# A change to a kernel

A Trainium2 kernel in raw Bass for eight cores. Each change is traced through the code before it is run; then its result is given, and at the end why.

## The inputs

From the reference program:

~~~python
kernel_name = 'mk_seq_preln_d1_jaxref_1024_bda8b1'
def setup_inputs(seed: int = 0):
    np.random.seed(seed)
    _w = jnp.asarray
    def _L0_attn_setup():
        import jax, jax.numpy as jnp
        import numpy as np
        N_HEADS = 1
        LATENT_DIM = 1024
        SCALE = 1.0 / float(np.sqrt(LATENT_DIM * N_HEADS))
        key = jax.random.key(seed)
        kx, kq, ko = jax.random.split(key, 3)
        B, S, D = (4, 4096, 1024)
        x = jax.random.normal(kx, (B, S, D), dtype=jnp.float32)
        w_qkv = jax.random.normal(kq, (3 * N_HEADS * (LATENT_DIM // N_HEADS), D), dtype=jnp.float32) * 0.02
        w_o = jax.random.normal(ko, (LATENT_DIM, N_HEADS * (LATENT_DIM // N_HEADS)), dtype=jnp.float32) * 0.02
        return {'x': x, 'w_qkv': w_qkv, 'w_o': w_o}
    _L0_attn_in = _L0_attn_setup()
    def _L0_ffn_setup():
        import jax, jax.numpy as jnp
        import numpy as np
        EPS = 1e-06
        LN_EPS = 1e-05
        def _absmean_core(W):
            gamma = jnp.mean(jnp.abs(W)) + EPS
            Ws = W / gamma
            Wq = jnp.sign(Ws) * jnp.minimum(jnp.round(jnp.abs(Ws)), 1.0)
            return (Wq, gamma)
        @jax.custom_vjp
        def absmean(W):
            return _absmean_core(W)[0]
        def _absmean_fwd(W):
            Wq, gamma = _absmean_core(W)
            return (Wq, gamma)
        def _absmean_bwd(gamma, g):
            return (g / gamma,)
        absmean.defvjp(_absmean_fwd, _absmean_bwd)
        def layernorm(x, w, b, eps=LN_EPS):
            mu = jnp.mean(x, axis=-1, keepdims=True)
            var = jnp.mean((x - mu) ** 2, axis=-1, keepdims=True)
            return (x - mu) * jax.lax.rsqrt(var + eps) * w + b
        key = jax.random.key(seed)
        k1, k2, k3 = jax.random.split(key, 3)
        d, h = (1024, 4096)
        B, T = (8, 2048)
        return {'x': jax.random.normal(k1, (B, T, d), jnp.float32), 'W_fc': jax.random.normal(k2, (h, d), jnp.float32), 'ln_w': jnp.ones((h,), jnp.float32), 'ln_b': jnp.zeros((h,), jnp.float32), 'W_proj': jax.random.normal(k3, (d, h), jnp.float32)}
    _L0_ffn_in = _L0_ffn_setup()
    _d = {
        "L0_attn_x": _L0_attn_in["x"],
        "L0_attn_w_qkv": _L0_attn_in["w_qkv"],
        "L0_attn_w_o": _L0_attn_in["w_o"],
        "L0_ffn_W_fc": _L0_ffn_in["W_fc"],
        "L0_ffn_ln_w": _L0_ffn_in["ln_w"],
        "L0_ffn_ln_b": _L0_ffn_in["ln_b"],
        "L0_ffn_W_proj": _L0_ffn_in["W_proj"],
    }
    _x0 = _d["L0_attn_x"]
    _d["L0_attn_x"] = jax.random.normal(jax.random.fold_in(jax.random.key(seed), 1), (16, 2048, 1024), dtype=_x0.dtype)
    del _x0
    return _d
~~~

## The kernel

This version passes the check below. Parts that the changes do not touch are left out, as marked.

~~~python
import numpy as np
import concourse.bass as bass
import concourse.mybir as mybir
from concourse.bass_utils import run_bass_kernel_spmd
from contextlib import ExitStack
F32 = mybir.dt.float32
I32 = mybir.dt.int32
BF16 = mybir.dt.bfloat16
F16 = mybir.dt.float16
F8 = mybir.dt.float8e4
AX = mybir.AxisListType.X
OP = mybir.AluOpType
AF = mybir.ActivationFunctionType
NCORES = 8
NT = 4096
D = 1024
H = 4096
NB = 8
NJ = 32
EPS = 1e-5
QEPS = 1e-6
INV_H = 1.0 / 4096.0
INV_W = 1.0 / float(D * H)
LSCALE = 1024.0
XO = list(range(4, 16)) + list(range(4))
SCAN0, SCAN1 = 1, 26
def scan_tiles(j):
    if not SCAN0 <= j < SCAN1:
        return []
    n = SCAN1 - SCAN0
    return list(range(32 * (j - SCAN0) // n, 32 * (j - SCAN0 + 1) // n))
def scan_on_act(t):
    return t % 2 == 1
J_GP = 27
J_QP = 29
N_QP0 = NJ - J_QP
LA = 4
K_V = 11
K_ABS = 6
def build_nc():
    nc = bass.Bass("TRN2", target_bir_lowering=False)
    dx = nc.dram_tensor("x", [NT, D], F32, kind="ExternalInput").ap()
    dwv = nc.dram_tensor("wv", [D, D], F32, kind="ExternalInput").ap()
    dwo = nc.dram_tensor("wo", [D, D], F32, kind="ExternalInput").ap()
    dwf = nc.dram_tensor("wf", [16, 128, 2048], F32, kind="ExternalInput").ap()
    dwp = nc.dram_tensor("wp", [H, D], F32, kind="ExternalInput").ap()
    dlnw = nc.dram_tensor("lnw", [128, 32], F32, kind="ExternalInput").ap()
    dlnb = nc.dram_tensor("lnb", [128, 32], F32, kind="ExternalInput").ap()
    dident = nc.dram_tensor("ident", [128, 128], F32, kind="ExternalInput").ap()
    dout = nc.dram_tensor("out", [NT, D], F32, kind="ExternalOutput").ap()
    xg = dx.rearrange("(g p) d -> g p d", p=128)
    og = dout.rearrange("(g p) d -> g p d", p=128)
    wvg = dwv.rearrange("(c p) d -> c p d", p=128)
# ... lines 54 to 56 left out
    ps = lambda n, w: es.enter_context(nc.psum_tensor(n, [128, w], F32))
    sem = lambda n: es.enter_context(nc.semaphore(n))
    top = [(nc.sbuf_base + 31) // 32 * 32]
    def at(n, shape, dt, offset):
        return nc.alloc_sbuf_tensor_at(n, shape, dt, offset=offset)
    def new(n, shape, dt, nbytes):
        o = top[0]
        top[0] += (nbytes + 31) // 32 * 32
        return at(n, shape, dt, o)
    with es:
        big = top[0]
        top[0] += 131072
        WF = at("WF", [128, NJ, D], F32, big)
        WO1 = at("WO1", [128, 4, D], F32, big + 114688)
        G = at("G", [128, NJ, 2, 512], F16, big)
        QP = at("QP", [128, NJ, D], F8, big + 65536)
        hi32 = big + 98304
        U = at("U", [128, D], F32, hi32)
        AV = [at(f"AV{k}", [128, D], F32, hi32 + 4096 * (1 + k)) for k in range(2)]
        ATT1 = at("ATT1", [128, D], F32, hi32 + 12288)
        XE = [at(f"XE{k}", [128, D], F32, hi32 + 16384 + 4096 * k) for k in range(2)]
        HLm = [at(f"HL{k}", [128, 2, D], F16, hi32 + 24576 + 4096 * k) for k in range(2)]
        wv_at = top[0]
        QF = new("QF", [128, NJ, D], F8, 32768)
        WV = at("WV", [128, 8, D], F32, wv_at)
        wo_at = top[0]
        LT = new("LT", [128, 2, 8, 512], F16, 16384)
        WO0 = at("WO0", [128, 4, D], F32, wo_at)
        XR = [new(f"XR{k}", [128, D], F32, 4096) for k in range(4)]
        ATT0 = new("ATT0", [128, D], F32, 4096)
        s_at = top[0]
        S1 = new("S1", [128, 512], F32, 2048)
        S2 = new("S2", [128, 512], F32, 2048)
        gt_at = top[0]
        GT = [new(f"GT{k}", [128, 512], F32, 2048) for k in range(2)]
        i16_at = top[0]
        GSQ = new("GSQ", [128, 512], F32, 2048)
# ... lines 94 to 96 left out
        HL = lambda gr: (HL0 if gr < 4 else HLm)[gr % 2]
        ATT = [ATT0, ATT1]
        lnw = new("lnw_c", [128, 32], F32, 128)
        lnb = new("lnb_c", [128, 32], F32, 128)
        LW = new("LW", [128, NJ, 6], BF16, 384)
# ... lines 102 to 104 left out
        def cols(n):
            a = _c[0]
            _c[0] += n
            return small[:, a:a + n]
        one = cols(1); selu = cols(1); selv = cols(1)
        mx = cols(1); icc = cols(1); cc = cols(1)
        bnp = cols(24); mv1 = cols(8); mv2 = cols(8)
# ... lines 112 to 114 left out
        pscan = cols(32)
        gsum = cols(1); tf = cols(1); tp = cols(1)
        m3 = cols(4); t3 = cols(4); rc3 = cols(4); r3 = cols(4); r3c = cols(4); nmr = cols(4)
        FB = ps("FB", 2048)
        PB = ps("PB", 2048)
        F = [FB[:, 512 * k:512 * k + 512] for k in range(4)]
        P = [PB[:, 1024 * k:1024 * k + 1024] for k in range(2)]
        d_cfg = sem("d_cfg")
        d_ring = [sem(f"d_ring{k}") for k in range(4)]
        d_wv = [sem(f"d_wv{k}") for k in range(4)]
        d_wo = [sem(f"d_wo{k}") for k in range(4)]
        d_wf = [sem(f"d_wf{k}") for k in range(16)]
# ... lines 127 to 132 left out
        v_gf = sem("v_gf"); v_tf = sem("v_tf"); v_qf = sem("v_qf")
        v_scp = sem("v_scp"); v_gp = sem("v_gp"); v_tp = sem("v_tp"); v_qp = sem("v_qp")
# ... lines 135 to 139 left out
        a_scf = sem("a_scf"); a_sf = sem("a_sf"); a_scp = sem("a_scp"); a_sp = sem("a_sp")
        a_gelu = sem("a_gelu"); a_sq = sem("a_sq")
        a_r4 = sem("a_r4"); a_l4 = sem("a_l4")
        a_ev = sem("a_ev")
        g_s1 = sem("g_s1"); g_s2 = sem("g_s2")
# ... lines 145 to 147 left out
        ring = []
# ... lines 149 to 154 left out
        at_ring = {what: 80 + m for m, what in enumerate(ring)}
        def landed(r):
            return d_ring[r % 4], 16 * (r // 4 + 1)
        def released(m):
            what, n = ring[m]
            if what == "ln2":
                return v_lo, n + 1
            if what == "att":
                return v_acc, n + 1
            return v_wa, 16 + n + 1
        block = es.enter_context(nc.Block())
        @block.sync
        def _(sync):
            sync.dma_start(out=ident[:], in_=dident[:]).then_inc(d_cfg, 16)
            sync.dma_start(out=lnw[:], in_=dlnw[:]).then_inc(d_cfg, 16)
            sync.dma_start(out=lnb[:], in_=dlnb[:]).then_inc(d_cfg, 16)
            for n in range(16):
                if n >= 4:
                    sync.wait_ge(p_sv, n - 3)
                sync.dma_start(out=XR[n % 4][:], in_=xg[XO[n], :, :]).then_inc(d_ring[n % 4], 16)
            for k in range(4):
                WO, h = (WO0, k) if k < 2 else (WO1, k - 2)
                sync.dma_start(out=WO[:, 2 * h:2 * h + 2, :],
                               in_=wog[2 * k:2 * k + 2].rearrange("c p d -> p c d")).then_inc(d_wo[k], 16)
            for k in range(16):
                if k >= 14:
                    sync.wait_ge(v_wa, 2 * (k - 14) + 14)
                sync.dma_start(out=WF[:, 2 * k:2 * k + 2, :],
                               in_=dwf[k].rearrange("p (j d) -> p j d", j=2)).then_inc(d_wf[k], 16)
            def transposes(gr):
                sync.wait_ge(v_lo, gr + 1)
                for s in range(2):
                    sync.dma_start_transpose(out=LT[:, s, :, 128 * (gr % 4):128 * (gr % 4) + 128],
                                             in_=HL(gr)[:, s, :]).then_inc(d_tr[gr % 2], 16)
            def scanned(q):
                sync.wait_ge(a_scp if scan_on_act(q) else v_scp, q // 2 + 1)
            for t in range(32):
                if t < 4:
                    sync.wait_ge(v_lo, t + 1)
                else:
                    scanned(t - 4)
                r = 16 + t
                sync.dma_start(out=XR[r % 4][:], in_=wpg[t, :, :]).then_inc(d_ring[r % 4], 16)
            for u in range(32):
                if u < 4:
                    scanned(28 + u)
                else:
                    sync.wait_ge(v_qp, u - 3)
                r = 48 + u
                sync.dma_start(out=XR[r % 4][:], in_=wpg[u, :, :]).then_inc(d_ring[r % 4], 16)
            def load(m):
                if m < 4:
                    sync.wait_ge(v_qp, 29 + m)
                else:
                    s, v = released(m - 4)
                    sync.wait_ge(s, v)
                what, n = ring[m]
                if what == "ln2":
                    src = xg[n, :, :]
                elif what == "att":
                    src = xg[16 + n, :, :]
                else:
                    src = wvg[n, :, :] if n < 8 else wog[n - 8, :, :]
                r = 80 + m
                sync.dma_start(out=XR[r % 4][:], in_=src).then_inc(d_ring[r % 4], 16)
            m = 0
            for b in range(1, NB):
# ... lines 222 to 232 left out
        def _(gpsimd):
            for j in range(NJ):
                gpsimd.wait_ge(a_gelu, j + 1)
                if j == 0:
                    gpsimd.tensor_copy(out=S1[:], in_=GT[j % 2][:]).then_inc(g_s1, 1)
                else:
                    gpsimd.wait_ge(g_s1, j)
                    gpsimd.tensor_tensor(out=S1[:], in0=S1[:], in1=GT[j % 2][:], op=OP.add).then_inc(g_s1, 1)
                gpsimd.wait_ge(a_sq, j + 1)
                if j == 0:
                    gpsimd.tensor_copy(out=S2[:], in_=GSQ[:]).then_inc(g_s2, 1)
                else:
                    gpsimd.wait_ge(g_s2, j)
                    gpsimd.tensor_tensor(out=S2[:], in0=S2[:], in1=GSQ[:], op=OP.add).then_inc(g_s2, 1)
            gpsimd.wait_ge(v_qf, 32)
            for gr in range(2):
                gpsimd.dma_start(out=XE[gr][:], in_=xg[gr, :, :]).then_inc(d_xe[gr], 16)
            for gr in range(31):
                if gr < 3:
                    gpsimd.wait_ge(v_rest, gr + 1)
                else:
                    gpsimd.wait_ge(v_pf, gr + 1)
                gpsimd.dma_start(out=og[gr, :, :], in_=XE[gr % 2][:]).then_inc(d_out[gr % 2], 16)
                if gr + 2 < 32:
                    gpsimd.wait_ge(d_out[gr % 2], 16 * (gr // 2 + 1))
                    gpsimd.dma_start(out=XE[gr % 2][:], in_=xg[gr + 2, :, :]).then_inc(d_xe[gr % 2], 16)
            for hh in range(2):
                gpsimd.wait_ge(v_pf, 32 + hh)
                gpsimd.dma_start(out=og[31, :, 512 * hh:512 * hh + 512],
                                 in_=XE[1][:, 512 * hh:512 * hh + 512]).then_inc(d_out[1], 16)
            gpsimd.wait_ge(d_out[0], 16 * 16)
            gpsimd.wait_ge(d_out[1], 16 * 17)
        @block.scalar
        def _(scalar):
            def sign_f(j):
                if j == 0:
                    scalar.wait_ge(v_tf, 1)
                scalar.activation(out=QF[:, j, :], in_=WF[:, j, :], func=AF.Sign, saturate=False,
                                  bias=tf).then_inc(a_sf, 1)
            def sign_p(u):
                s, v = landed(48 + u)
                scalar.wait_ge(s, v)
                if u == 0:
                    scalar.wait_ge(v_tp, 1)
                scalar.activation(out=QP[:, u, :], in_=XR[(48 + u) % 4][:], func=AF.Sign, saturate=False,
                                  bias=tp).then_inc(a_sp, 1)
            def ln2(b):
                scalar.wait_ge(v_rc2, b + 1)
                scalar.activation(out=r2, in_=rc2, func=AF.Sqrt, scale=LSCALE * LSCALE).then_inc(a_r2, 1)
                for g in range(4):
                    gr = 4 * b + g
                    r = at_ring[("ln2", gr)]
                    scalar.wait_ge(v_l, gr + 1)
                    if gr >= 6:
                        scalar.wait_ge(d_tr[gr % 2], 32 * (gr // 2 - 2))
                    scalar.activation(out=HL(gr)[:, 0, :], in_=XR[r % 4][:], func=AF.Copy).then_inc(a_hi, 1)
            def stats(b):
                scalar.wait_ge(v_rc3, b + 1)
                scalar.activation(out=r3, in_=rc3, func=AF.Sqrt).then_inc(a_r3, 1)
            def abs_f(k):
                scalar.wait_ge(d_wf[k], 16)
                for j in range(2 * k, 2 * k + 2):
                    if j % 2 == 0 and k >= K_V:
                        continue
                    n = j if k < K_V else K_V + k
                    if n >= 2:
                        scalar.wait_ge(a_scf, n - 1)
                    scalar.activation(out=P[n % 2], in_=WF[:, j, :], func=AF.Abs,
                                      accum_out=pscan[:, j:j + 1]).then_inc(a_scf, 1)
            def hi_0(g):
                scalar.wait_ge(v_l, g + 1)
                if g >= 2:
                    scalar.wait_ge(p_tr, 4 * (g - 2) + 4)
                scalar.activation(out=HL(g)[:, 0, :], in_=XR[XO.index(g) % 4][:], func=AF.Copy).then_inc(a_hi, 1)
            def evict_hi(g):
                for h in range(2):
                    u = 4 * g + h
                    scalar.wait_ge(p_tr, u + 1)
                    scalar.activation(out=LT[:, 0, 4 * h:4 * h + 4, 128 * g:128 * g + 128],
                                      in_=F[u % 3].rearrange("p (c t) -> p c t", t=128),
                                      func=AF.Copy).then_inc(a_ev, 1)
            scalar.preload_act_table(AF.Sqrt)
            for q in range(8):
                k = 2 * (q % 2)
                scalar.wait_ge(v_rc1, q + 1)
                scalar.activation(out=r1[:, k:k + 2], in_=rc1[:, k:k + 2], func=AF.Sqrt).then_inc(a_r1, 1)
                if 2 <= q < 6:
                    scalar.dma_start(out=WV[:, 2 * (q - 2):2 * (q - 2) + 2, :],
                                     in_=wvg[2 * (q - 2):2 * (q - 2) + 2].rearrange("c p d -> p c d")
                                     ).then_inc(d_wv[q - 2], 16)
# ... lines 323 to 339 left out
            for b in range(NB):
                for j in range(NJ):
                    c = NJ * b + j
                    if b == 0 and j + LA < NJ:
                        sign_f(j + LA)
                    scalar.wait_ge(p_fc, c + 1)
                    if c >= 2:
                        scalar.wait_ge(v_g, c - 1)
                        if c < 34:
                            scalar.wait_ge(g_s1, min(c - 1, 32))
                    scalar.activation(out=GT[c % 2][:], in_=F[j % 4], func=AF.Gelu,
                                      scale=1.0 / LSCALE).then_inc(a_gelu, 1)
                    if 1 <= c <= NJ:
                        scalar.wait_ge(g_s2, c)
                    elif c > NJ:
                        scalar.wait_ge(v_s2, c - NJ)
                    scalar.wait_ge(a_gelu, c + 1)
                    scalar.activation(out=GSQ[:], in_=GT[c % 2][:], func=AF.Square).then_inc(a_sq, 1)
                    if b == 0:
                        for t in scan_tiles(j):
                            if not scan_on_act(t):
                                continue
                            s, v = landed(16 + t)
                            scalar.wait_ge(s, v)
                            k = t // 2
                            if k >= 2:
                                scalar.wait_ge(a_scp, k - 1)
                            scalar.activation(out=P[k % 2], in_=XR[(16 + t) % 4][:], func=AF.Abs,
                                              accum_out=pscan[:, t:t + 1]).then_inc(a_scp, 1)
                        if j >= J_QP:
                            if j == J_QP:
                                scalar.wait_ge(v_qf, 24)
                            sign_p(j - J_QP)
                if b == 0:
# ... lines 374 to 396 left out
        def _(tensor):
            def spread(col, out, signal):
                last = None
                for c in range(8):
                    last = tensor.matmul(out=out[:, 128 * c:128 * c + 128],
                                         lhsT=col[:, c:c + 1].to_broadcast([128, 128]),
                                         rhs=ident[:], start=True, stop=True, skip_group_check=True)
                last.then_inc(signal, 1)
            def sums(b):
                last = None
                for q in range(4):
                    for k, S in enumerate((S1, S2)):
                        last = tensor.matmul(out=F[2][:, 2 * q + k:2 * q + k + 1],
                                             lhsT=S[:, 128 * q:128 * q + 128], rhs=one,
                                             start=True, stop=True, skip_group_check=True)
                last.then_inc(p_stat, 1)
# ... lines 413 to 417 left out
            for n in range(16):
# ... lines 419 to 422 left out
                for hh in range(2):
                    tensor.matmul(out=F[hh], lhsT=rb, rhs=XR[n % 4][:, 512 * hh:512 * hh + 512],
                                  start=(n == 0), stop=(n == 15), skip_group_check=True)
                tensor.matmul(out=F[2][:, 0:2], lhsT=rb, rhs=mv1[:, 2 * m:2 * m + 2],
                              start=(n == 0), stop=(n == 15), skip_group_check=True).then_inc(p_sv, 1)
            tensor.wait_ge(v_v, 1)
            spread(vcol, FB[:, 0:1024], p_vb)
# ... lines 430 to 456 left out
            for b in range(NB):
# ... lines 458 to 488 left out
                if b == 0:
                    O = [P[0], P[1], FB[:, 0:1024]]
                    tensor.wait_ge(v_tp, 1)
                    for j in range(NJ):
# ... lines 493 to 507 left out
                        if j == 0:
                            tensor.wait_ge(g_s1, NJ)
                            tensor.wait_ge(g_s2, NJ)
# ... lines 511 to 575 left out
        def _(vector):
            def group_stats(tile, out):
                vector.bn_stats(out=bnp[:, 0:6], in_=tile[:, 0:512])
                vector.bn_stats(out=bnp[:, 6:12], in_=tile[:, 512:1024])
                vector.drain()
                vector.bn_aggr(out=out, in_=bnp[:, 0:12])
            def split3(src, dst):
                vector.tensor_copy(out=dst(0), in_=src)
                vector.drain()
                vector.tensor_tensor(out=split[:], in0=src, in1=dst(0), op=OP.subtract)
                vector.drain()
                vector.tensor_copy(out=dst(1), in_=split[:])
                vector.drain()
                vector.tensor_tensor(out=dst(2), in0=split[:], in1=dst(1), op=OP.subtract)
            def attend(tile, row, col, c):
                return vector.scalar_tensor_tensor(out=tile, in0=tile, scalar=1.0, in1=row,
                                                   op0=OP.mult, op1=OP.mult, accum_out=col[:, c:c + 1])
            def ln2_l(b):
                for g in range(4):
                    gr = 4 * b + g
                    r = XO.index(gr) if b == 0 else at_ring[("ln2", gr)]
                    s, v = landed(r)
                    vector.wait_ge(s, v)
                    vector.tensor_tensor(out=XR[r % 4][:], in0=XR[r % 4][:], in1=ATT[b // 4][:], op=OP.add)
                    vector.drain()
                    group_stats(XR[r % 4], mv2[:, 2 * g:2 * g + 2])
                vector.drain()
                mean = mv2.rearrange("p (g k) -> p g k", k=2)[:, :, 0]
                var = mv2.rearrange("p (g k) -> p g k", k=2)[:, :, 1]
                vector.tensor_scalar(out=ve, in0=var, scalar1=EPS, scalar2=None, op0=OP.add)
                vector.drain()
                vector.reciprocal(out=rc2, in_=ve).then_inc(v_rc2, 1)
                vector.wait_ge(a_r2, b + 1)
                vector.scalar_tensor_tensor(out=nb2, in0=mean, scalar=-1.0, in1=r2, op0=OP.mult, op1=OP.mult)
                vector.drain()
                for g in range(4):
                    gr = 4 * b + g
                    r = XO.index(gr) if b == 0 else at_ring[("ln2", gr)]
                    vector.tensor_scalar(out=XR[r % 4][:], in0=XR[r % 4][:], scalar1=r2[:, g:g + 1],
                                         scalar2=nb2[:, g:g + 1], op0=OP.mult, op1=OP.add).then_inc(v_l, 1)
            def ln2_lo(gr):
                r = XO.index(gr) if gr < 4 else at_ring[("ln2", gr)]
                vector.wait_ge(v_l, gr + 1)
                vector.wait_ge(a_hi, gr + 1)
                vector.tensor_tensor(out=HL(gr)[:, 1, :], in0=XR[r % 4][:], in1=HL(gr)[:, 0, :],
                                     op=OP.subtract).then_inc(v_lo, 1)
            def ln2(b):
                ln2_l(b)
                for g in range(4):
                    ln2_lo(4 * b + g)
            def evict_lo(g):
                for h in range(2):
                    u = 4 * g + 2 + h
                    vector.wait_ge(p_tr, u + 1)
                    vector.tensor_copy(out=LT[:, 1, 4 * h:4 * h + 4, 128 * g:128 * g + 128],
                                       in_=F[u % 3].rearrange("p (c t) -> p c t", t=128)).then_inc(v_ev, 1)
            def quant_f(j):
                vector.wait_ge(a_sf, j + 1)
                vector.scalar_tensor_tensor(out=QF[:, j, :], in0=WF[:, j, :], scalar=tf, in1=QF[:, j, :],
                                            op0=OP.is_gt, op1=OP.min, saturate=False).then_inc(v_qf, 1)
            def quant_p(u):
                vector.wait_ge(a_sp, u + 1)
                vector.scalar_tensor_tensor(out=QP[:, u, :], in0=XR[(48 + u) % 4][:], scalar=tp, in1=QP[:, u, :],
                                            op0=OP.is_gt, op1=OP.min, saturate=False).then_inc(v_qp, 1)
            def threshold(src, out):
                vector.tensor_scalar(out=out, in0=src, scalar1=INV_W, scalar2=QEPS, op0=OP.mult, op1=OP.add)
                vector.drain()
                return vector.tensor_scalar(out=out, in0=out, scalar1=0.5, scalar2=None, op0=OP.mult)
# ... lines 644 to 661 left out
            def first(gr, ps):
                xe = XE[gr % 2]
                vector.wait_ge(d_xe[gr % 2], 16 * (gr // 2 + 1))
                vector.wait_ge(p_proj, gr + 1)
                vector.scalar_tensor_tensor(out=xe[:], in0=ps, scalar=r3c[:, gr:gr + 1], in1=xe[:],
                                            op0=OP.mult, op1=OP.add).then_inc(v_pf, 1)
            def rest(gr):
                xe = XE[gr % 2]
                vector.drain()
                vector.scalar_tensor_tensor(out=xe[:], in0=U[:], scalar=nmr[:, gr:gr + 1], in1=xe[:],
                                            op0=OP.mult, op1=OP.add)
                vector.drain()
                vector.tensor_tensor(out=xe[:], in0=xe[:], in1=AV[0][:], op=OP.add).then_inc(v_rest, 1)
# ... lines 675 to 743 left out
            for q in range(8):
                m = 2 * (q % 2)
                for i in range(2):
                    n = 2 * q + i
                    s, v = landed(n)
                    vector.wait_ge(s, v)
                    vector.bn_stats(out=bnp[:, 12 * i:12 * i + 6], in_=XR[n % 4][:, 0:512])
                    vector.bn_stats(out=bnp[:, 12 * i + 6:12 * i + 12], in_=XR[n % 4][:, 512:1024])
                vector.drain()
                if q >= 2:
                    vector.wait_ge(p_sv, 2 * q - 2)
                for i in range(2):
                    vector.bn_aggr(out=mv1[:, 2 * (m + i):2 * (m + i) + 2], in_=bnp[:, 12 * i:12 * i + 12])
# ... lines 757 to 771 left out
            for c in range(8):
                vector.wait_ge(d_wo[c // 2], 16)
                attend((WO0 if c < 4 else WO1)[:, c % 4, :], FB[:, 0:1024], acol, c).then_inc(v_wa, 1)
            vector.drain().then_inc(v_a, 1)
            vector.wait_ge(p_ab, 1)
# ... lines 777 to 787 left out
            for k in range(K_V, 16):
                vector.wait_ge(d_wf[k], 16)
                vector.tensor_reduce(out=pscan[:, 2 * k:2 * k + 1], in_=WF[:, 2 * k, :], axis=AX, op=OP.add,
                                     apply_absolute_value=True)
            vector.wait_ge(a_scf, 16 + K_V)
            vector.drain()
            vector.reduce_sum(out=gsum, in_=pscan, axis=AX).then_inc(v_gf, 1)
            vector.wait_ge(p_gf, 1)
            threshold(F[3][:, 0:1], tf).then_inc(v_tf, 1)
            for j in range(LA):
                quant_f(j)
            for b in range(NB):
                for j in range(NJ):
# ... lines 801 to 805 left out
                    if b == 0 and j + LA < NJ:
                        quant_f(j + LA)
                    if b >= 1:
                        vector.wait_ge(a_sq, c + 1)
                        if j == 0:
                            vector.wait_ge(p_stat, b)
                            vector.tensor_copy(out=S1[:], in_=g[:])
                            vector.tensor_copy(out=S2[:], in_=GSQ[:]).then_inc(v_s2, 1)
                        else:
                            vector.tensor_tensor(out=S1[:], in0=S1[:], in1=g[:], op=OP.add)
                            vector.tensor_tensor(out=S2[:], in0=S2[:], in1=GSQ[:], op=OP.add).then_inc(v_s2, 1)
# ... lines 817 to 819 left out
                    if b == 0:
                        for t in scan_tiles(j):
                            if scan_on_act(t):
                                continue
                            s, v = landed(16 + t)
                            vector.wait_ge(s, v)
                            vector.tensor_reduce(out=pscan[:, t:t + 1], in_=XR[(16 + t) % 4][:], axis=AX, op=OP.add,
                                                 apply_absolute_value=True).then_inc(v_scp, 1)
                        if j == SCAN1 - 1:
                            vector.wait_ge(a_scp, 16)
                            vector.drain()
                            vector.reduce_sum(out=gsum, in_=pscan, axis=AX).then_inc(v_gp, 1)
                        if j == J_GP:
                            vector.wait_ge(p_gp, 1)
                            threshold(PB[:, 2044:2045], tp).then_inc(v_tp, 1)
                        if j >= J_QP:
                            quant_p(j - J_QP)
# ... lines 837 to 893 left out
_NC_CACHE = None
def kernel(L0_attn_x, L0_attn_w_qkv, L0_attn_w_o, L0_ffn_W_fc, L0_ffn_ln_w,
# ... lines 896 to 906 left out
    if _NC_CACHE is None:
        _NC_CACHE = build_nc()
# ... lines 909 to 920 left out
~~~

## The check

Each version is built for the chip and then run in the instruction-level simulator with its race detector on. The run must end, and the outputs must be finite and agree with the reference within bounds. A version can fail by a data race, a semaphore race, a deadlock, NaN or inf, wrong values, a read of memory that it has not written, or a refusal by the build. The simulator fills memory that was never written with NaN and refuses most reads of bytes that still belong to an earlier tile.

## Change 1, to the kernel above

~~~diff
--- before.py
+++ after.py
@@ -24,19 +24,17 @@
 LSCALE = 1024.0
 XO = list(range(4, 16)) + list(range(4))
 SCAN0, SCAN1 = 1, 26
-def scan_tiles(j):
+def scan_pairs(j):
     if not SCAN0 <= j < SCAN1:
         return []
     n = SCAN1 - SCAN0
-    return list(range(32 * (j - SCAN0) // n, 32 * (j - SCAN0 + 1) // n))
-def scan_on_act(t):
-    return t % 2 == 1
+    return list(range(16 * (j - SCAN0) // n, 16 * (j - SCAN0 + 1) // n))
 J_GP = 27
 J_QP = 29
 N_QP0 = NJ - J_QP
 LA = 4
-K_V = 11
-K_ABS = 6
+K_V = (0, 8, 10, 12, 14)
+K_ABS = 8
 def build_nc():
     nc = bass.Bass("TRN2", target_bir_lowering=False)
     dx = nc.dram_tensor("x", [NT, D], F32, kind="ExternalInput").ap()
@@ -79,10 +77,14 @@
         wv_at = top[0]
         QF = new("QF", [128, NJ, D], F8, 32768)
         WV = at("WV", [128, 8, D], F32, wv_at)
-        wo_at = top[0]
+        lt_at = top[0]
         LT = new("LT", [128, 2, 8, 512], F16, 16384)
-        WO0 = at("WO0", [128, 4, D], F32, wo_at)
+        WO0 = at("WO0", [128, 4, D], F32, lt_at)
+        xr_at = top[0]
         XR = [new(f"XR{k}", [128, D], F32, 4096) for k in range(4)]
+        XR2 = [at(f"XRpair{k}", [128, 2 * D], F32, xr_at + 8192 * k) for k in range(2)]
+        XS = [at(f"XS{n}", [128, D], F32, wv_at + 4096 * n) for n in range(8)]
+        XS += [at(f"XS{8 + n}", [128, D], F32, lt_at + 4096 * n) for n in range(4)] + XR
         ATT0 = new("ATT0", [128, D], F32, 4096)
         s_at = top[0]
         S1 = new("S1", [128, 512], F32, 2048)
@@ -121,6 +123,7 @@
         P = [PB[:, 1024 * k:1024 * k + 1024] for k in range(2)]
         d_cfg = sem("d_cfg")
         d_ring = [sem(f"d_ring{k}") for k in range(4)]
+        d_x = [sem(f"d_x{k}") for k in range(12)]
         d_wv = [sem(f"d_wv{k}") for k in range(4)]
         d_wo = [sem(f"d_wo{k}") for k in range(4)]
         d_wf = [sem(f"d_wf{k}") for k in range(16)]
@@ -131,7 +134,7 @@
         v_rc1 = sem("v_rc1"); v_v = sem("v_v"); v_a = sem("v_a"); v_wa = sem("v_wa"); v_att = sem("v_att")
         v_rc2 = sem("v_rc2"); v_l = sem("v_l"); v_lo = sem("v_lo")
         v_gf = sem("v_gf"); v_tf = sem("v_tf"); v_qf = sem("v_qf")
-        v_scp = sem("v_scp"); v_gp = sem("v_gp"); v_tp = sem("v_tp"); v_qp = sem("v_qp")
+        v_gp = sem("v_gp"); v_tp = sem("v_tp"); v_qp = sem("v_qp")
         v_hi = sem("v_hi"); v_s2 = sem("v_s2"); v_g = sem("v_g"); v_ev = sem("v_ev"); v_i16 = sem("v_i16")
         v_uv = sem("v_uv"); v_uvs = sem("v_uvs")
         v_rc3 = sem("v_rc3"); v_pf = sem("v_pf"); v_rest = sem("v_rest")
@@ -141,7 +144,6 @@
         a_gelu = sem("a_gelu"); a_sq = sem("a_sq")
         a_r4 = sem("a_r4"); a_l4 = sem("a_l4")
         a_ev = sem("a_ev")
-        g_s1 = sem("g_s1"); g_s2 = sem("g_s2")
         p_tr = sem("p_tr"); p_mx = sem("p_mx"); p_sv = sem("p_sv"); p_vb = sem("p_vb"); p_ab = sem("p_ab")
         p_gf = sem("p_gf"); p_gp = sem("p_gp"); p_fc = sem("p_fc"); p_proj = sem("p_proj")
         p_stat = sem("p_stat"); p_uv = sem("p_uv"); p_uvs = sem("p_uvs"); p_svb = sem("p_svb")
@@ -152,7 +154,7 @@
                 ring += [("att", n) for n in range(16)]
             if b == 3:
                 ring += [("wa", n) for n in range(16)]
-        at_ring = {what: 80 + m for m, what in enumerate(ring)}
+        at_ring = {what: 68 + m for m, what in enumerate(ring)}
         def landed(r):
             return d_ring[r % 4], 16 * (r // 4 + 1)
         def released(m):
@@ -169,11 +171,18 @@
             sync.dma_start(out=lnw[:], in_=dlnw[:]).then_inc(d_cfg, 16)
             sync.dma_start(out=lnb[:], in_=dlnb[:]).then_inc(d_cfg, 16)
             for n in range(16):
-                if n >= 4:
-                    sync.wait_ge(p_sv, n - 3)
-                sync.dma_start(out=XR[n % 4][:], in_=xg[XO[n], :, :]).then_inc(d_ring[n % 4], 16)
+                if n < 12:
+                    sync.dma_start(out=XS[n][:], in_=xg[XO[n], :, :]).then_inc(d_x[n], 16)
+                else:
+                    sync.dma_start(out=XS[n][:], in_=xg[XO[n], :, :]).then_inc(d_ring[n - 12], 16)
+            for k in range(4):
+                sync.wait_ge(p_sv, 2 * k + 2)
+                sync.dma_start(out=WV[:, 2 * k:2 * k + 2, :],
+                               in_=wvg[2 * k:2 * k + 2].rearrange("c p d -> p c d")).then_inc(d_wv[k], 16)
             for k in range(4):
                 WO, h = (WO0, k) if k < 2 else (WO1, k - 2)
+                if k < 2:
+                    sync.wait_ge(p_sv, 2 * k + 10)
                 sync.dma_start(out=WO[:, 2 * h:2 * h + 2, :],
                                in_=wog[2 * k:2 * k + 2].rearrange("c p d -> p c d")).then_inc(d_wo[k], 16)
             for k in range(16):
@@ -186,21 +195,19 @@
                 for s in range(2):
                     sync.dma_start_transpose(out=LT[:, s, :, 128 * (gr % 4):128 * (gr % 4) + 128],
                                              in_=HL(gr)[:, s, :]).then_inc(d_tr[gr % 2], 16)
-            def scanned(q):
-                sync.wait_ge(a_scp if scan_on_act(q) else v_scp, q // 2 + 1)
             for t in range(32):
                 if t < 4:
                     sync.wait_ge(v_lo, t + 1)
                 else:
-                    scanned(t - 4)
-                r = 16 + t
+                    sync.wait_ge(a_scp, (t - 4) // 2 + 1)
+                r = 4 + t
                 sync.dma_start(out=XR[r % 4][:], in_=wpg[t, :, :]).then_inc(d_ring[r % 4], 16)
             for u in range(32):
                 if u < 4:
-                    scanned(28 + u)
+                    sync.wait_ge(a_scp, 15 + u // 2)
                 else:
                     sync.wait_ge(v_qp, u - 3)
-                r = 48 + u
+                r = 36 + u
                 sync.dma_start(out=XR[r % 4][:], in_=wpg[u, :, :]).then_inc(d_ring[r % 4], 16)
             def load(m):
                 if m < 4:
@@ -215,7 +222,7 @@
                     src = xg[16 + n, :, :]
                 else:
                     src = wvg[n, :, :] if n < 8 else wog[n - 8, :, :]
-                r = 80 + m
+                r = 68 + m
                 sync.dma_start(out=XR[r % 4][:], in_=src).then_inc(d_ring[r % 4], 16)
             m = 0
             for b in range(1, NB):
@@ -231,19 +238,6 @@
                     m += 1
         @block.gpsimd
         def _(gpsimd):
-            for j in range(NJ):
-                gpsimd.wait_ge(a_gelu, j + 1)
-                if j == 0:
-                    gpsimd.tensor_copy(out=S1[:], in_=GT[j % 2][:]).then_inc(g_s1, 1)
-                else:
-                    gpsimd.wait_ge(g_s1, j)
-                    gpsimd.tensor_tensor(out=S1[:], in0=S1[:], in1=GT[j % 2][:], op=OP.add).then_inc(g_s1, 1)
-                gpsimd.wait_ge(a_sq, j + 1)
-                if j == 0:
-                    gpsimd.tensor_copy(out=S2[:], in_=GSQ[:]).then_inc(g_s2, 1)
-                else:
-                    gpsimd.wait_ge(g_s2, j)
-                    gpsimd.tensor_tensor(out=S2[:], in0=S2[:], in1=GSQ[:], op=OP.add).then_inc(g_s2, 1)
             gpsimd.wait_ge(v_qf, 32)
             for gr in range(2):
                 gpsimd.dma_start(out=XE[gr][:], in_=xg[gr, :, :]).then_inc(d_xe[gr], 16)
@@ -264,17 +258,17 @@
             gpsimd.wait_ge(d_out[1], 16 * 17)
         @block.scalar
         def _(scalar):
-            def sign_f(j):
+            def sign_f(j, n=1):
                 if j == 0:
                     scalar.wait_ge(v_tf, 1)
-                scalar.activation(out=QF[:, j, :], in_=WF[:, j, :], func=AF.Sign, saturate=False,
-                                  bias=tf).then_inc(a_sf, 1)
+                scalar.activation(out=QF[:, j:j + n, :], in_=WF[:, j:j + n, :], func=AF.Sign, saturate=False,
+                                  bias=tf).then_inc(a_sf, n)
             def sign_p(u):
-                s, v = landed(48 + u)
+                s, v = landed(36 + u)
                 scalar.wait_ge(s, v)
                 if u == 0:
                     scalar.wait_ge(v_tp, 1)
-                scalar.activation(out=QP[:, u, :], in_=XR[(48 + u) % 4][:], func=AF.Sign, saturate=False,
+                scalar.activation(out=QP[:, u, :], in_=XR[(36 + u) % 4][:], func=AF.Sign, saturate=False,
                                   bias=tp).then_inc(a_sp, 1)
             def ln2(b):
                 scalar.wait_ge(v_rc2, b + 1)
@@ -290,20 +284,23 @@
                 scalar.wait_ge(v_rc3, b + 1)
                 scalar.activation(out=r3, in_=rc3, func=AF.Sqrt).then_inc(a_r3, 1)
             def abs_f(k):
+                if k in K_V:
+                    return
+                n = k - sum(v < k for v in K_V)
                 scalar.wait_ge(d_wf[k], 16)
-                for j in range(2 * k, 2 * k + 2):
-                    if j % 2 == 0 and k >= K_V:
-                        continue
-                    n = j if k < K_V else K_V + k
-                    if n >= 2:
-                        scalar.wait_ge(a_scf, n - 1)
-                    scalar.activation(out=P[n % 2], in_=WF[:, j, :], func=AF.Abs,
-                                      accum_out=pscan[:, j:j + 1]).then_inc(a_scf, 1)
+                if n >= 1:
+                    scalar.wait_ge(a_scf, n)
+                if k < 15:
+                    scalar.activation(out=PB[:].rearrange("p (j d) -> p j d", j=2), in_=WF[:, 2 * k:2 * k + 2, :],
+                                      func=AF.Abs, accum_out=pscan[:, k:k + 1]).then_inc(a_scf, 1)
+                else:
+                    scalar.activation(out=P[0], in_=WF[:, 31, :], func=AF.Abs,
+                                      accum_out=pscan[:, 16:17]).then_inc(a_scf, 1)
             def hi_0(g):
                 scalar.wait_ge(v_l, g + 1)
                 if g >= 2:
                     scalar.wait_ge(p_tr, 4 * (g - 2) + 4)
-                scalar.activation(out=HL(g)[:, 0, :], in_=XR[XO.index(g) % 4][:], func=AF.Copy).then_inc(a_hi, 1)
+                scalar.activation(out=HL(g)[:, 0, :], in_=XR[g][:], func=AF.Copy).then_inc(a_hi, 1)
             def evict_hi(g):
                 for h in range(2):
                     u = 4 * g + h
@@ -316,10 +313,6 @@
                 k = 2 * (q % 2)
                 scalar.wait_ge(v_rc1, q + 1)
                 scalar.activation(out=r1[:, k:k + 2], in_=rc1[:, k:k + 2], func=AF.Sqrt).then_inc(a_r1, 1)
-                if 2 <= q < 6:
-                    scalar.dma_start(out=WV[:, 2 * (q - 2):2 * (q - 2) + 2, :],
-                                     in_=wvg[2 * (q - 2):2 * (q - 2) + 2].rearrange("c p d -> p c d")
-                                     ).then_inc(d_wv[q - 2], 16)
             for k in range(K_ABS):
                 abs_f(k)
             scalar.wait_ge(v_rc2, 1)
@@ -340,32 +333,26 @@
             for b in range(NB):
                 for j in range(NJ):
                     c = NJ * b + j
-                    if b == 0 and j + LA < NJ:
-                        sign_f(j + LA)
+                    if b == 0 and j % 2 == 0 and j + LA < NJ:
+                        sign_f(j + LA, 2)
                     scalar.wait_ge(p_fc, c + 1)
                     if c >= 2:
                         scalar.wait_ge(v_g, c - 1)
-                        if c < 34:
-                            scalar.wait_ge(g_s1, min(c - 1, 32))
                     scalar.activation(out=GT[c % 2][:], in_=F[j % 4], func=AF.Gelu,
                                       scale=1.0 / LSCALE).then_inc(a_gelu, 1)
-                    if 1 <= c <= NJ:
-                        scalar.wait_ge(g_s2, c)
-                    elif c > NJ:
-                        scalar.wait_ge(v_s2, c - NJ)
+                    if c >= 1:
+                        scalar.wait_ge(v_s2, c)
                     scalar.wait_ge(a_gelu, c + 1)
                     scalar.activation(out=GSQ[:], in_=GT[c % 2][:], func=AF.Square).then_inc(a_sq, 1)
                     if b == 0:
-                        for t in scan_tiles(j):
-                            if not scan_on_act(t):
-                                continue
-                            s, v = landed(16 + t)
-                            scalar.wait_ge(s, v)
-                            k = t // 2
-                            if k >= 2:
-                                scalar.wait_ge(a_scp, k - 1)
-                            scalar.activation(out=P[k % 2], in_=XR[(16 + t) % 4][:], func=AF.Abs,
-                                              accum_out=pscan[:, t:t + 1]).then_inc(a_scp, 1)
+                        for k in scan_pairs(j):
+                            for t in (2 * k, 2 * k + 1):
+                                s, v = landed(4 + t)
+                                scalar.wait_ge(s, v)
+                            if k >= 1:
+                                scalar.wait_ge(a_scp, k)
+                            scalar.activation(out=PB[:], in_=XR2[k % 2][:], func=AF.Abs,
+                                              accum_out=pscan[:, k:k + 1]).then_inc(a_scp, 1)
                         if j >= J_QP:
                             if j == J_QP:
                                 scalar.wait_ge(v_qf, 24)
@@ -421,7 +408,7 @@
                     tensor.wait_ge(a_r1, n // 2 + 1)
                 rb = r1[:, m:m + 1].to_broadcast([128, 128])
                 for hh in range(2):
-                    tensor.matmul(out=F[hh], lhsT=rb, rhs=XR[n % 4][:, 512 * hh:512 * hh + 512],
+                    tensor.matmul(out=F[hh], lhsT=rb, rhs=XS[n][:, 512 * hh:512 * hh + 512],
                                   start=(n == 0), stop=(n == 15), skip_group_check=True)
                 tensor.matmul(out=F[2][:, 0:2], lhsT=rb, rhs=mv1[:, 2 * m:2 * m + 2],
                               start=(n == 0), stop=(n == 15), skip_group_check=True).then_inc(p_sv, 1)
@@ -506,8 +493,7 @@
                             if j == 31:
                                 last.then_inc(p_proj, 1)
                         if j == 0:
-                            tensor.wait_ge(g_s1, NJ)
-                            tensor.wait_ge(g_s2, NJ)
+                            tensor.wait_ge(v_s2, NJ)
                             sums(0)
                     tensor.wait_ge(v_rc3, 1)
                     last = None
@@ -593,7 +579,7 @@
             def ln2_l(b):
                 for g in range(4):
                     gr = 4 * b + g
-                    r = XO.index(gr) if b == 0 else at_ring[("ln2", gr)]
+                    r = gr if b == 0 else at_ring[("ln2", gr)]
                     s, v = landed(r)
                     vector.wait_ge(s, v)
                     vector.tensor_tensor(out=XR[r % 4][:], in0=XR[r % 4][:], in1=ATT[b // 4][:], op=OP.add)
@@ -610,11 +596,11 @@
                 vector.drain()
                 for g in range(4):
                     gr = 4 * b + g
-                    r = XO.index(gr) if b == 0 else at_ring[("ln2", gr)]
+                    r = gr if b == 0 else at_ring[("ln2", gr)]
                     vector.tensor_scalar(out=XR[r % 4][:], in0=XR[r % 4][:], scalar1=r2[:, g:g + 1],
                                          scalar2=nb2[:, g:g + 1], op0=OP.mult, op1=OP.add).then_inc(v_l, 1)
             def ln2_lo(gr):
-                r = XO.index(gr) if gr < 4 else at_ring[("ln2", gr)]
+                r = gr if gr < 4 else at_ring[("ln2", gr)]
                 vector.wait_ge(v_l, gr + 1)
                 vector.wait_ge(a_hi, gr + 1)
                 vector.tensor_tensor(out=HL(gr)[:, 1, :], in0=XR[r % 4][:], in1=HL(gr)[:, 0, :],
@@ -629,13 +615,18 @@
                     vector.wait_ge(p_tr, u + 1)
                     vector.tensor_copy(out=LT[:, 1, 4 * h:4 * h + 4, 128 * g:128 * g + 128],
                                        in_=F[u % 3].rearrange("p (c t) -> p c t", t=128)).then_inc(v_ev, 1)
-            def quant_f(j):
-                vector.wait_ge(a_sf, j + 1)
-                vector.scalar_tensor_tensor(out=QF[:, j, :], in0=WF[:, j, :], scalar=tf, in1=QF[:, j, :],
-                                            op0=OP.is_gt, op1=OP.min, saturate=False).then_inc(v_qf, 1)
+            def abs_f(k):
+                vector.wait_ge(d_wf[k], 16)
+                vector.tensor_reduce(out=pscan[:, k:k + 1], in_=WF[:, 2 * k:2 * k + 2, :].rearrange("p j d -> p (j d)"),
+                                     axis=AX, op=OP.add, apply_absolute_value=True)
+            def quant_f(j, n=1):
+                vector.wait_ge(a_sf, j + n)
+                vector.scalar_tensor_tensor(out=QF[:, j:j + n, :], in0=WF[:, j:j + n, :], scalar=tf,
+                                            in1=QF[:, j:j + n, :], op0=OP.is_gt, op1=OP.min,
+                                            saturate=False).then_inc(v_qf, n)
             def quant_p(u):
                 vector.wait_ge(a_sp, u + 1)
-                vector.scalar_tensor_tensor(out=QP[:, u, :], in0=XR[(48 + u) % 4][:], scalar=tp, in1=QP[:, u, :],
+                vector.scalar_tensor_tensor(out=QP[:, u, :], in0=XR[(36 + u) % 4][:], scalar=tp, in1=QP[:, u, :],
                                             op0=OP.is_gt, op1=OP.min, saturate=False).then_inc(v_qp, 1)
             def threshold(src, out):
                 vector.tensor_scalar(out=out, in0=src, scalar1=INV_W, scalar2=QEPS, op0=OP.mult, op1=OP.add)
@@ -745,10 +736,12 @@
                 m = 2 * (q % 2)
                 for i in range(2):
                     n = 2 * q + i
-                    s, v = landed(n)
-                    vector.wait_ge(s, v)
-                    vector.bn_stats(out=bnp[:, 12 * i:12 * i + 6], in_=XR[n % 4][:, 0:512])
-                    vector.bn_stats(out=bnp[:, 12 * i + 6:12 * i + 12], in_=XR[n % 4][:, 512:1024])
+                    if n < 12:
+                        vector.wait_ge(d_x[n], 16)
+                    else:
+                        vector.wait_ge(d_ring[n - 12], 16)
+                    vector.bn_stats(out=bnp[:, 12 * i:12 * i + 6], in_=XS[n][:, 0:512])
+                    vector.bn_stats(out=bnp[:, 12 * i + 6:12 * i + 12], in_=XS[n][:, 512:1024])
                 vector.drain()
                 if q >= 2:
                     vector.wait_ge(p_sv, 2 * q - 2)
@@ -773,6 +766,7 @@
                 vector.wait_ge(d_wo[c // 2], 16)
                 attend((WO0 if c < 4 else WO1)[:, c % 4, :], FB[:, 0:1024], acol, c).then_inc(v_wa, 1)
             vector.drain().then_inc(v_a, 1)
+            abs_f(0)
             vector.wait_ge(p_ab, 1)
             vector.tensor_copy(out=ATT0[:], in_=FB[:, 0:1024]).then_inc(v_att, 1)
             vector.drain()
@@ -785,13 +779,13 @@
             ln2_lo(3)
             evict_lo(2)
             evict_lo(3)
-            for k in range(K_V, 16):
-                vector.wait_ge(d_wf[k], 16)
-                vector.tensor_reduce(out=pscan[:, 2 * k:2 * k + 1], in_=WF[:, 2 * k, :], axis=AX, op=OP.add,
-                                     apply_absolute_value=True)
-            vector.wait_ge(a_scf, 16 + K_V)
-            vector.drain()
-            vector.reduce_sum(out=gsum, in_=pscan, axis=AX).then_inc(v_gf, 1)
+            for k in K_V[1:]:
+                abs_f(k)
+            vector.wait_ge(d_wf[15], 16)
+            vector.tensor_reduce(out=pscan[:, 15:16], in_=WF[:, 30, :], axis=AX, op=OP.add, apply_absolute_value=True)
+            vector.wait_ge(a_scf, 16 - len(K_V))
+            vector.drain()
+            vector.reduce_sum(out=gsum, in_=pscan[:, 0:17], axis=AX).then_inc(v_gf, 1)
             vector.wait_ge(p_gf, 1)
             threshold(F[3][:, 0:1], tf).then_inc(v_tf, 1)
             for j in range(LA):
@@ -803,32 +797,24 @@
                     g = GT[c % 2]
                     vector.tensor_scalar(out=G[:, j, 0, :], in0=g[:], scalar1=lnw[:, j:j + 1], scalar2=None,
                                          op0=OP.mult).then_inc(v_hi, 1)
-                    if b == 0 and j + LA < NJ:
-                        quant_f(j + LA)
-                    if b >= 1:
-                        vector.wait_ge(a_sq, c + 1)
-                        if j == 0:
+                    if b == 0 and j % 2 == 0 and j + LA < NJ:
+                        quant_f(j + LA, 2)
+                    vector.wait_ge(a_sq, c + 1)
+                    if j == 0:
+                        if b >= 1:
                             vector.wait_ge(p_stat, b)
-                            vector.tensor_copy(out=S1[:], in_=g[:])
-                            vector.tensor_copy(out=S2[:], in_=GSQ[:]).then_inc(v_s2, 1)
-                        else:
-                            vector.tensor_tensor(out=S1[:], in0=S1[:], in1=g[:], op=OP.add)
-                            vector.tensor_tensor(out=S2[:], in0=S2[:], in1=GSQ[:], op=OP.add).then_inc(v_s2, 1)
+                        vector.tensor_copy(out=S1[:], in_=g[:])
+                        vector.tensor_copy(out=S2[:], in_=GSQ[:]).then_inc(v_s2, 1)
+                    else:
+                        vector.tensor_tensor(out=S1[:], in0=S1[:], in1=g[:], op=OP.add)
+                        vector.tensor_tensor(out=S2[:], in0=S2[:], in1=GSQ[:], op=OP.add).then_inc(v_s2, 1)
                     vector.wait_ge(v_hi, c + 1)
                     vector.scalar_tensor_tensor(out=G[:, j, 1, :], in0=g[:], scalar=lnw[:, j:j + 1],
                                                 in1=G[:, j, 0, :], op0=OP.mult, op1=OP.subtract).then_inc(v_g, 1)
                     if b == 0:
-                        for t in scan_tiles(j):
-                            if scan_on_act(t):
-                                continue
-                            s, v = landed(16 + t)
-                            vector.wait_ge(s, v)
-                            vector.tensor_reduce(out=pscan[:, t:t + 1], in_=XR[(16 + t) % 4][:], axis=AX, op=OP.add,
-                                                 apply_absolute_value=True).then_inc(v_scp, 1)
                         if j == SCAN1 - 1:
                             vector.wait_ge(a_scp, 16)
-                            vector.drain()
-                            vector.reduce_sum(out=gsum, in_=pscan, axis=AX).then_inc(v_gp, 1)
+                            vector.reduce_sum(out=gsum, in_=pscan[:, 0:16], axis=AX).then_inc(v_gp, 1)
                         if j == J_GP:
                             vector.wait_ge(p_gp, 1)
                             threshold(PB[:, 2044:2045], tp).then_inc(v_tp, 1)
~~~

### Trace

1. Hunks in order.
 - `scan_pairs` replaces `scan_tiles` and `scan_on_act`; `K_V` becomes a tuple; `K_ABS` becomes 8.
 - `XR2` and `XS` alias QF, LT and XR. `d_x[12]` is added; `v_scp`, `g_s1` and `g_s2` go.
 - Ring bases move: 16→4, 48→36, 80→68.
 - sync loads 16 x tiles at once, then WV and WO behind `p_sv`; scan refills wait on `a_scp`.
 - gpsimd loses the S1/S2 sums.
 - scalar: `sign_f` takes pairs, `abs_f` (for k < 15) and the scan write all of PB, and the WV loads are removed.
 - tensor reads `XS[n]`, and `sums(0)` waits on `v_s2`.
 - vector: ln2 ring indices, `abs_f`, paired `quant_f`, bn_stats on XS, S1/S2 in batch 0, no scan.

2. Aliases. QF is 32768 bytes at `wv_at`, so `XS[0..7]` at `wv_at + 4096*n` fill it exactly, and WV lies over it. LT is 16384 bytes, so `XS[8..11]` lie over LT and WO0. The four XR tiles are consecutive 4096-byte allocations, so `XR2[0]` is XR[0..1] and `XR2[1]` is XR[2..3]. No new SBUF bytes are taken.

3. Can a weight load overwrite an x tile still in use? `WV[:, 2k:2k+2]` covers XS[2k] and XS[2k+1] and waits `p_sv >= 2k+2`. `p_sv` is incremented by the last matmul of each n, so k=0 waits for n=0,1 and k=3 for n=6,7. WO0 k=0 covers XS[8,9] and waits 10; k=1 covers XS[10,11] and waits 12. The vector bn_stats of those tiles come before `v_rc1`, then `a_r1`, then the matmul. The PE section says matmuls complete in program order. All closed.

4. Does the tensor engine see landed XS? Vector waits `d_x[n] >= 16`, or `d_ring[n-12] >= 16`, before bn_stats; tensor waits `a_r1 >= n//2+1`, which follows through `v_rc1`. Each d_x serves one DMA, so no increments mix.

5. Ring numbering. Tiles n=12..15 are XO = 0..3, in XR[0..3], each adding 16 to d_ring[0..3]. `landed(g)` is (d_ring[g], 16) for g in 0..3. Scan tile t uses r=4+t: t=0 gives d_ring[0] at 32, t=31 gives r=35, value 144. Projection tile u=0 is r=36, value 160; u=31 is r=67. The second ring starts at 68. The shift of 12 is a multiple of 4, so slots stay, and no value repeats. `hi_0` reads `XR[g]`, the slot `ln2_l` wrote in place.

6. Scan schedule. n=25: j=1 gives range(0,0), j=2 gives pair 0, j=4 pair 1, j=25 range(15,16). All 16 pairs run by j=25. Refill t=4 and t=5 wait `a_scp >= 1`, freeing XR2[0]; t=6 waits 2; t=31 waits 14, freeing pair 13, whose slots are XR[2..3]. For u=0,1 the wait is 15 (pair 14, XR[0..1]); for u=2,3 it is 16. Correct slots. Vector waits `a_scp >= 16` at j=25 after its `v_g` for c=25; scalar runs pair 15 after GSQ of c=25, needing nothing later from vector. No cycle. The removed drain covered vector's own pscan writes, which no longer exist in the scan.

7. PB as scratch. Each scan waits `a_scp >= k`, so writes to PB are serialised. The last abs writes precede `a_scf >= 11`, `v_gf`, `p_gf`, `v_tf` and the first `sign_f`, so the scan cannot meet them. `PB[:, 2044:2045]` is read by vector after `p_gp`, which depends on `v_gp`, after all scans. Projection into P waits `v_tp`. An ACTIVATE over four banks is a 2048-element fp32 write; the ScalarE page gives 4K as the PSUM free limit. The earlier version already used two banks per instruction and both halves of PB.

8. Abs counts. `K_V` holds 5 values. Scalar handles the other ten of k=0..14, plus k=15 (row 31 into column 16): 11 increments, equal to `16 - len(K_V)`. Its `n` is 0 for k=1, 1 for k=2, 5 for k=6, 10 for k=15, each the count so far. Vector fills columns 0, 8, 10, 12, 14 and 15 (row 30). `pscan[:, 0:17]` is thus fully written, with vector's drain before the reduce. The 3-D accumulator form sums "along the free dim"; both later dims are free steps. The rest of scalar's calls to `abs_f` are in left-out lines.

9. Could vector's early `abs_f(0)` block? It needs d_wf[0]. sync reaches it after WO loads whose waits are `p_sv` 10 and 12, reached without vector's later work. Scalar's first seven abs need d_wf[7]; sync first waits on `v_wa` at k=14. No cycle.

10. Paired sign and quant. j=0 handles rows 4,5; j=26 rows 30,31. `a_sf` goes 4, 6, ..., 32 and `quant_f(j, 2)` waits j+2, matching. Is an increment of 2 from a compute engine legal? The Trainium skill's summary says compute semaphores increment by 1, as against 16 for DMA; the language text says they "can". No refusal of 2 is stated, so some risk stays open. Tensor's odd thresholds are passed by the same even steps. G[c] overlays WF[c//2], quantised well before; `v_qf >= 24` still guards QP, and 24 is a value reached.

11. S1/S2 in batch 0. Scalar GSQ of c waits `v_s2 >= c`, vector's S2 of c waits `a_sq >= c+1`: at c=0 no wait, at c=1 it needs S2(0), at c=31 needs 31, at c=32 needs 32. No cycle. The read of S1 at c=1 follows `a_sq >= 2`, hence `v_s2 >= 1`, which comes after S1(0) on the FIFO vector queue, so no stale S1. GELU of c waits `v_g >= c-1`, after vector's reads of that GT slot. `sums(0)` waits `v_s2 >= 32`; batch 1 overwrites S1 after `p_stat >= 1`.

12. `v_s2` now counts 32 more than before. Any left-out tensor wait on `v_s2` for `sums(b)` with b >= 1 would then be met a batch early. Those lines are not printed, and the wait may equally be on `v_g`, whose count is unchanged; no printed line fails.

13. Weighing. No printed line gives a fault. Open points are the increment by 2 and the unseen `sums(b)` wait. The riskiest new access is the WV/WO0 load over live XS tiles, closed by `sync.wait_ge(p_sv, 2 * k + 2)` and `sync.wait_ge(p_sv, 2 * k + 10)`. The forecast is that the check passes, with a data race on S1 the likeliest alternative.

Verdict before the run: it passes the check (chance of passing: 77 in 100).

### Result

The version read memory that it had not written, or went out of bounds.

~~~text
RuntimeError: Attempt to read data for sbuf tensor XRpair0_63 (id: 26) accessed memory that's potentially conflicting with
  - XR0_59 (line 59, 
~~~

## Trying a fix

The message names a read through `XRpair0_63` of bytes that `XR0_59` holds; 63 and 26 belong to the reading tensor, 59 to the conflicting one, and the text is cut after "line 59,". `XRpair0` is `XR2[0]`, placed at `xr_at` over XR[0] and XR[1]. The ring loads write those bytes as `XR[r % 4]`, but the new scan reads them as `XR2[k % 2]`. Its first run is pair 0 at j=2. The addresses agree, as step 2 says, but nothing ever writes through the pair tensor, so its bytes still belong to another tensor. `XRpair1` has the same slip. Writer and reader have to use one tensor. Making the four XR entries slices of the pair tensors mends both pairs once, at the declaration. XS[0..11], WV and WO0 are each written and read under their own tensor.

~~~diff
--- before.py
+++ after.py
@@ -81,7 +81,6 @@
         LT = new("LT", [128, 2, 8, 512], F16, 16384)
         WO0 = at("WO0", [128, 4, D], F32, lt_at)
-        xr_at = top[0]
-        XR = [new(f"XR{k}", [128, D], F32, 4096) for k in range(4)]
-        XR2 = [at(f"XRpair{k}", [128, 2 * D], F32, xr_at + 8192 * k) for k in range(2)]
+        XR2 = [new(f"XRpair{k}", [128, 2 * D], F32, 8192) for k in range(2)]
+        XR = [XR2[k // 2][:, D * (k % 2):D * (k % 2) + D] for k in range(4)]
         XS = [at(f"XS{n}", [128, D], F32, wv_at + 4096 * n) for n in range(8)]
         XS += [at(f"XS{8 + n}", [128, D], F32, lt_at + 4096 * n) for n in range(4)] + XR
~~~

Loads, in-place ln2 writes, scans and sign reads now all name the pair tensors, so no foreign owner remains. Two allocations of 8192 bytes replace four of 4096, leaving every address and the total unchanged. The entries of XR become access patterns; `[:]` and column slices already work on such objects, as `dident[:]` shows. The remaining risk is a later fault that the stopped run hid, chiefly an unprinted wait on `v_s2` for later batches. A pass is more likely than not. Chance of passing: 80 in 100.

The patched version passed the check.

The run confirms that one shared tensor per pair satisfies the check; the patched version was not run on a chip. Addresses, waits and loaded bytes are as before, so the patch only quiets the check, and it gives up nothing of the change. "WV and WO0 are each written and read under their own tensor" rests partly on left-out lines: the reads of WV are not printed.

## Why change 1 failed

The deciding rule stands in the check's text: most reads of bytes that still belong to an earlier tile are refused, and here an overlapping tensor counts as one even when the addresses agree. Before the change, the ring loads and both engines' scans named the same XR tensor, so no such read arose. The waits cover both halves of a pair and the four tiles were consecutive, so a chip would likely have read the same loaded bytes.

The trace in hindsight. Step 2 stopped too soon; its addresses are right. It closed on "No new SBUF bytes are taken" without asking whether equal addresses make two tensors interchangeable for this check. Steps 6 and 7 then followed the slots and the PB output of the scan, not the name under which its input had been written. Step 13's "No printed line gives a fault", like "no printed line fails" in step 12, is false: the definition of `XR2`, the loads into XR and the scan are all printed.

Step 11 rested on the FIFO queue to rule out a stale S1. The Trainium skill's VectorE page says that same-engine order alone does not make a read-after-write safe. What helps here is that `v_s2` is awaited through `a_sq`.

The possible fault of step 12, an early `v_s2` wait, would lie in lines that the patch does not touch. The patched version keeps those counts, and the check reported nothing. The increments by 2 of step 10 stand there too, and passed.

To carry over. When a change lays a second allocated tensor over an existing one, check for each read that its bytes were last written under the tensor that the read names. Right addresses and waits alone do not satisfy this checker; writing and reading through views of a single tensor keeps the owner the same.
